# A change to a kernel

A Trainium2 kernel in raw Bass. Each change is traced through the code before it is run; then its result is given, and at the end why.

## The inputs

From the reference program:

~~~python
kernel_name = 'mk_flamingo_gated_d1_seqx_r4_1c35ac'
~~~

The reference program's inputs, by name, type and shape:

~~~text
x: float32 [32, 128, 512]
ctx_2048: float32 [32, 128, 512]
g_xattn: float32 [1]
g_ffn: float32 [1]
L0_xattn_Wq: float32 [512, 128]
L0_xattn_Wkv: float32 [1024, 128]
L0_xattn_Wout: float32 [128, 512]
L0_xattn_bout: float32 [128]
L0_ffn_w_gate: float32 [2048, 512]
L0_ffn_w_up: float32 [2048, 512]
L0_ffn_w_down: float32 [512, 2048]
~~~

## The kernel

This version passes the check below. Parts that the changes do not touch are left out, as marked.

~~~python
import concourse.bass as bass
from concourse import mybir
from contextlib import ExitStack
# ... lines 4 to 9 stand in the diff
def gated_cross_attention_and_bitlinear_ffn(
    nc, x, ctx, g_xattn, g_ffn, WqT, WkvT, WoutT, bout, w_gateT, w_upT, w_downT, hadamard, eye, y
):
    B, C, N = x.shape
    HID = WqT.shape[1]
    D = 64
    H = HID // D
    NP = H // 2
    NT = N // 128
    FF = w_gateT.shape[1]
    FC = FF // 128
    FS = FF // 512
    LN_EPS = 1e-5
    Q_EPS = 1e-5
# ... lines 24 to 26 left out
    with cm:
        def sb(name, shape, dt):
            return cm.enter_context(nc.sbuf_tensor(name, shape, dt))
        def pb(name, shape, dt):
            return cm.enter_context(nc.psum_tensor(name, shape, dt))
        def sem(name):
            return cm.enter_context(nc.semaphore(name))
        eye32 = sb("eye32", [128, 128], F32)
        eye16 = sb("eye16", [128, 128], F16)
        had16 = sb("had16", [128, 128], F16)
        ones32 = sb("ones32", [128, 128], F32)
        wqkv_hi = sb("wqkv_hi", [C, 3 * HID], F16)
# ... lines 39 to 56 stand in the diff
        a_mv = sb("a_mv", [128, 2], F32)
        a_rs = sb("a_rs", [128, 2], F32)
        xn = sb("xn", [128, N], F32)
# ... lines 60 to 73 stand in the diff
        xb = sb("xb", [128, N], F32)
        y1 = sb("y1", [128, N], F32)
        c_stat = sb("c_stat", [128, 6], F32)
        c_mv = sb("c_mv", [128, 2], F32)
# ... lines 78 to 83 left out
        th = sb("th", [128, 2, 512], F32)
        hb = sb("hb", [128, 2, FF], F32)
        hT = sb("hT", [128, 2, FF], F16)
        hq = hb[:, 0, 0:FF // 2].bitcast(F16)
        hqT = hT[:, 0, :].bitcast(BF16).rearrange("p (a t) -> p a t", a=FC)
        yo = z[:, 1, :]
        psA = pb("psA", [128, 2, 512], F32)
        psS = pb("psS", [128, 2, 512], F32)
# ... lines 92 to 117 stand in the diff
        o_free = sem("o_free")
        xb_done = sem("xb_done")
        c_chain = sem("c_chain")
        c_var, c_rstd = sem("c_var"), sem("c_rstd")
# ... lines 122 to 126 left out
        xq_scale = sem("xq_scale")
        th_done = sem("th_done")
        fly_v, fly_p = sem("fly_v"), sem("fly_p")
# ... lines 130 to 137 stand in the diff
        for h in range(H):
            O_ORDER.append(("pv", h))
            if h % 2 == 0 and h:
                O_ORDER.append(("oT", h // 2 - 1))
        O_ORDER += [("oT", NP - 1), ("out", 0)]
        O_USES = len(O_ORDER)
# ... lines 144 to 150 left out
        C_USES = len(C_ORDER)
# ... lines 152 to 155 left out
        FLY = 4
        def at(eng, s, per, n, k):
            v = n * per + k
            if isinstance(v, int):
                if v > 0:
                    eng.wait_ge(s, v)
                return
            eng.wait_ge(s, v)
        def before(u, uses):
            return (0, u - 2) if u >= 2 else (-1, max(v for v in range(uses) if v % 2 == u % 2))
        def o_use(name, i):
            return O_ORDER.index((name, i))
        def c_use(name, i):
            return C_ORDER.index((name, i))
        def c_free_count(u):
            if u == C_USES - 1:
                return y_done, 1, 1
# ... lines 173 to 231 stand in the diff
            o = hb[:, 1 - s % 2, :].rearrange("p (g two w) -> p g two w", two=2, w=w)
            return a, o
        def butterfly_waits(eng, n, s):
            if s == 0:
                at(eng, c_free_v, C_FREES_V, n, c_free_count(c_use("up", FS - 1))[2])
                at(eng, hq_done, 1, n, 0)
# ... lines 238 to 276 stand in the diff
                    heads = slice(4 * g + odd, 4 * g + odd + 3, 2)
                    own = slice(D * odd, D * odd + D)
                    for part, dst in ((2, k1[0:D, heads, :]), (3, k1[D:2 * D, heads, :]), (0, q1[0:D, heads, :]),
# ... lines 280 to 293 stand in the diff
            G = nc.gpsimd
            G.memset(minus_half[:], -0.5).then_inc(half_done, 1)
            G.memset(ln_eps[:], LN_EPS).then_inc(half_done, 1)
            pool.wait_ge(half_done, 2)
            def a_norm(n, par, _):
                at(pool, a_chain, A_CHAIN, n, 2)
                G.tensor_tensor(a_rs[:, 0:1], a_mv[:, 1:2], ln_eps[:], ALU.add).then_inc(a_var, 1)
# ... lines 301 to 307 stand in the diff
                G.tensor_tensor(c_hl[:, 1, :], ct[:], c_hl[:, 0, :], ALU.subtract).then_inc(a_lo, 1)
            def b_xb(n, par, _):
                at(pool, o_free, O_USES, n, 0)
                at(pool, x_in, 16, n, 16)
                G.tensor_tensor(xb[:], xt[:, par, :], bo[:, 1:2].to_broadcast([128, N]), ALU.add).then_inc(xb_done, 1)
            def c_norm(n, par, _):
                at(pool, c_chain, C_CHAIN, n, 2)
                G.tensor_tensor(c_rs[:, 0:1], c_mv[:, 1:2], ln_eps[:], ALU.add).then_inc(c_var, 1)
                at(pool, c_var, 1, n, 1)
                G.tensor_tensor(c_rs[:, 1:2], c_rs[:, 0:1], minus_half[:], ALU.pow).then_inc(c_rstd, 1)
                at(pool, c_chain, C_CHAIN, n, 3)
                at(pool, out_done, 16, n, 0)
                for stage in range(2):
# ... lines 321 to 325 left out
                    G.tensor_tensor(o[:, :, 0, :], a[:, :, 0, :], a[:, :, 1, :], ALU.add).then_inc(z_chain, 1)
                    G.tensor_tensor(o[:, :, 1, :], a[:, :, 0, :], a[:, :, 1, :], ALU.subtract).then_inc(z_chain, 1)
            def c_fly(n, par, s):
# ... lines 329 to 336 stand in the diff
            V.memset(ones32[:], 1.0).then_inc(ones_done, 1)
# ... lines 338 to 355 stand in the diff
            link(V.tensor_copy(wo_hi, wo_in))
# ... lines 357 to 383 stand in the diff
                at(dve, a_chain, A_CHAIN, n, 1)
                V.memset(idle[:], 0.0)
                V.bn_aggr(a_mv[:], a_stat[:]).then_inc(a_chain, 1)
                at(dve, a_rstd, 1, n, 1)
# ... lines 388 to 415 stand in the diff
                    return
                u = o_use("pv", h)
                at(dve, o_filled, O_USES, n, u + 1)
                o = psO[:, u % 2, 0:NT * (D + 1)].rearrange("p (t d) -> p t d", t=NT)
                at(dve, o_free, O_USES, n, u)
                V.reciprocal(rsum[:].unsqueeze(2), o[:, :, D:D + 1]).then_inc(o_rsum, 1)
# ... lines 422 to 424 left out
                V.tensor_tensor(O[:, :, h * D:(h + 1) * D], o[:, :, 0:D],
                                rsum[:].unsqueeze(2).to_broadcast([128, NT, D]), ALU.mult).then_inc(o_free, 1)
            def b_oT(n, par, p):
                at(dve, o_hi, NP, n, p + 1)
                V.tensor_tensor(OT[:, 1, p, :], psO[:, o_use("oT", p) % 2, :], OT[:, 0, p, :],
                                ALU.subtract).then_inc(o_free, 1)
            def b_out(n, par, _):
# ... lines 432 to 434 left out
                V.scalar_tensor_tensor(y1[:], psO[:, (O_USES - 1) % 2, :], tg[:, 0:1], xb[:], ALU.mult,
                                       ALU.add).then_inc(o_free, 1)
# ... lines 437 to 484 left out
            def c_hT(n, par, q):
                at(dve, c_hi, 1 + FS, n, 2 + q)
                fl = slice(512 * q, 512 * q + 512)
                V.tensor_tensor(hT[:, 1, fl], psC[:, c_use("hT", q) % 2, :], hT[:, 0, fl],
                                ALU.subtract).then_inc(c_free_v, 1)
            def c_had2(n, par, q):
                at(dve, c_free_a, C_FREES_A, n, c_free_count(c_use("had2", q))[2])
                V.tensor_reduce(cs[:, 8 + q:9 + q], hb[:, 1, 512 * q:512 * q + 512], AX.X, ALU.max,
                                apply_absolute_value=True).then_inc(f2_max, 1)
            def c_hq(n, par, _):
                at(dve, f2_max, FS, n, FS)
                V.tensor_reduce(cs[:, 0:1], cs[:, 8:8 + FS], AX.X, ALU.max).then_inc(c_chain, 1)
                at(dve, c_chain, C_CHAIN, n, 9)
                V.tensor_scalar(cs[:, 1:2], cs[:, 0:1], 128.0 ** -0.5, Q_EPS, ALU.mult, ALU.max).then_inc(c_chain, 1)
                at(dve, c_chain, C_CHAIN, n, 10)
                V.reciprocal(cs[:, 2:3], cs[:, 1:2]).then_inc(c_chain, 1)
                V.tensor_scalar(cs[:, 7:8], cs[:, 1:2], ws[:, 7:8], None, ALU.mult).then_inc(c_chain, 1)
                at(dve, c_chain, C_CHAIN, n, 12)
                V.tensor_scalar(cs[:, 3:4], cs[:, 2:3], 127.0, 128.0 ** -0.5, ALU.mult, ALU.mult).then_inc(c_chain, 1)
                at(dve, c_chain, C_CHAIN, n, 13)
                at(dve, c_filled, C_USES, n, 0)
                V.tensor_scalar(hq, hb[:, 1, :], cs[:, 3:4], MAGIC, ALU.mult, ALU.add).then_inc(hq_done, 1)
            def c_hqT(n, par, q):
                u = c_use("hqT", q)
                at(dve, c_filled, C_USES, n, u + 1)
                V.tensor_scalar(hqT[:, 4 * q:4 * q + 4, :].rearrange("p a t -> p (a t)"),
                                psC[:, u % 2, 0:256].bitcast(F16), MAGIC, None, ALU.subtract).then_inc(c_free_v, 1)
            def c_down(n, par, _):
                at(dve, c_filled, C_USES, n, C_USES)
# ... lines 514 to 520 stand in the diff
        def _(act):
            S = nc.scalar
# ... lines 523 to 549 stand in the diff
                at(act, o_filled, O_USES, n, 0)
                S.copy(OT[:, 0, p, :], psO[:, u % 2, :]).then_inc(o_hi, 1)
            def c_zT(n, par, _):
                at(act, c_filled, C_USES, n, c_use("zT", 0) + 1)
                S.copy(zT[:, 0, :], psC[:, c_use("zT", 0) % 2, :]).then_inc(c_hi, 1)
            def c_had(n, par, _):
# ... lines 556 to 558 left out
            def c_gu(n, par, s):
# ... lines 560 to 562 left out
                S.activation(th[:, 0, :], psC[:, g % 2, :], ACT.Tanh, scale=cs[:, 4:5]).then_inc(th_done, 1)
            def c_hT(n, par, q):
                u = c_use("hT", q)
                at(act, c_filled, C_USES, n, u + 1)
                S.copy(hT[:, 0, 512 * q:512 * q + 512], psC[:, u % 2, :]).then_inc(c_hi, 1)
            def c_had2(n, par, q):
# ... lines 569 to 575 stand in the diff
            mm = nc.tensor.matmul
            def split(out, a_hi, a_lo, b_hi, b_lo, first=True, last=True):
                mm(out, a_hi, b_hi, start=first, stop=False)
# ... lines 579 to 629 stand in the diff
            def b_s(n, par, hj):
                h, jt = hj
                use = h * NT + jt
                if jt == 0 and h % 4 == 0:
                    at(pe, heads_in[h // 4], 16 * 12, n, 16 * 12)
                    at(pe, max_in[h // 4], 16, n, 16)
                off, u = before(use, S_USES)
                at(pe, p_done, S_USES, n, off * S_USES + u + 1)
                keys = slice(128 * jt, 128 * jt + 128)
                mm(psS[:, use % 2, :], k1[:, h, keys], q1[:, h, :], start=True, stop=False)
                mm(psS[:, use % 2, :], k2[:, h, keys], q2[:, h, :], start=False, stop=True).then_inc(s_filled, 1)
            def b_pv(n, par, hi):
                h, it = hi
                use = o_use("pv", h)
# ... lines 644 to 655 stand in the diff
                use = o_use("oT", p)
                off, u = before(use, O_USES)
                at(pe, o_free, O_USES, n, max(u, o_use("pv", 2 * p + 1)) + 1)
                for it in range(NT):
                    last = nc.tensor.transpose(psO[:, use % 2, 128 * it:128 * it + 128],
                                               O[:, it, 128 * p:128 * p + 128], eye32[:])
                last.then_inc(o_filled, 1)
            def b_out(n, par, _):
                use = o_use("out", 0)
                at(pe, o_free, O_USES, n, use)
                for p in range(NP):
                    last = split(psO[:, use % 2, :], wout_hi[:, p, :], wout_lo[:, p, :], OT[:, 0, p, :],
                                 OT[:, 1, p, :], p == 0, p == NP - 1)
                last.then_inc(o_filled, 1)
            def c_bank(n, name, i):
                use = c_use(name, i)
                off, u = before(use, C_USES)
# ... lines 673 to 675 left out
            def c_zT(n, par, _):
                out = c_bank(n, "zT", 0)
                at(pe, z_chain, 4, n, 4)
                for b in range(NT):
                    last = nc.tensor.transpose(out[:, 128 * b:128 * b + 128], z[:, 0, 128 * b:128 * b + 128], eye32[:])
                last.then_inc(c_filled, 1)
# ... lines 682 to 684 left out
            def c_had(n, par, _):
                out = c_bank(n, "had", 0)
                at(pe, c_free_v, C_FREES_V, n, 1)
                for b in range(NT):
                    last = hadamard128(out[:, 128 * b:128 * b + 128], zT, 128 * b)
                last.then_inc(c_filled, 1)
            def c_xqT(n, par, _):
                out = c_bank(n, "xqT", 0)
                at(pe, c_free_a, C_FREES_A, n, 1)
                for b in range(NT):
                    last = nc.tensor.transpose(out[:, 64 * b:64 * b + 64].bitcast(F16), xq[:, 128 * b:128 * b + 128],
                                               eye16[:])
                last.then_inc(c_filled, 1)
            def c_gu(n, par, s):
                if s == 0:
# ... lines 700 to 705 stand in the diff
            def c_hT(n, par, q):
                out = c_bank(n, "hT", q)
                if q == 0:
                    at(pe, fly_v, FLY, n, FLY)
                    at(pe, fly_p, FLY, n, FLY)
                for b in range(4):
                    last = nc.tensor.transpose(out[:, 128 * b:128 * b + 128],
                                               hb[:, 0, 512 * q + 128 * b:512 * q + 128 * b + 128], eye32[:])
                last.then_inc(c_filled, 1)
            def c_had2(n, par, q):
                out = c_bank(n, "had2", q)
                at(pe, c_free_v, C_FREES_V, n, c_free_count(c_use("hT", q))[2])
                for b in range(4):
                    last = hadamard128(out[:, 128 * b:128 * b + 128], hT, 512 * q + 128 * b)
                last.then_inc(c_filled, 1)
            def c_hqT(n, par, q):
                out = c_bank(n, "hqT", q)
                at(pe, hq_done, 1, n, 1)
                for b in range(4):
                    last = nc.tensor.transpose(out[:, 64 * b:64 * b + 64].bitcast(F16),
                                               hq[:, 512 * q + 128 * b:512 * q + 128 * b + 128], eye16[:])
                last.then_inc(c_filled, 1)
# ... lines 728 to 737 stand in the diff
           L0_ffn_w_gate, L0_ffn_w_up, L0_ffn_w_down):
    import numpy as np
    import concourse.bacc as bacc
# ... lines 741 to 758 left out
~~~

## The check

Each version is built for the chip and then run in the instruction-level simulator with its race detector on. The run must end, and the outputs must be finite and agree with the reference within bounds. A version can fail by a data race, a semaphore race, a deadlock, NaN or inf, wrong values, a read of memory that it has not written, or a refusal by the build. The simulator fills memory that was never written with NaN and refuses most reads of bytes that still belong to an earlier tile.

## Change 1, to the kernel above

~~~diff
--- before.py
+++ after.py
@@ -4,6 +4,7 @@
 F32 = mybir.dt.float32
 F16 = mybir.dt.float16
 BF16 = mybir.dt.bfloat16
+F8 = mybir.dt.float8e4
 ALU = mybir.AluOpType
 ACT = mybir.ActivationFunctionType
 AX = mybir.AxisListType
@@ -39,18 +40,20 @@
         wqkv_lo = sb("wqkv_lo", [C, 3 * HID], F16)
         wout_hi = sb("wout_hi", [128, NP, C], F16)
         wout_lo = sb("wout_lo", [128, NP, C], F16)
-        wg_t = sb("wg_t", [128, NT, FF], BF16)
-        wu_t = sb("wu_t", [128, NT, FF], BF16)
-        wd_t = sb("wd_t", [128, FC, N], BF16)
+        wg_t = sb("wg_t", [128, NT, FF], F8)
+        wu_t = sb("wu_t", [128, NT, FF], F8)
+        wd_t = sb("wd_t", [128, FC, N], F8)
         gates = sb("gates", [128, 2], F32)
         tg = sb("tg", [128, 2], F32)
         bo = sb("bo", [128, 2], F32)
         ws = sb("ws", [128, 16], F32)
+        w_abs_sum = sb("w_abs_sum", [128, 4], F32)
         minus_half = sb("minus_half", [128, 1], F32)
         ln_eps = sb("ln_eps", [128, 1], F32)
         idle = sb("idle", [128, 1], F32)
         shift = sb("shift", [128, 1], F32)
         magic = sb("magic", [128, 1], F32)
+        w_seen = sb("w_seen", [128, 1], F32)
         xt = sb("xt", [128, 2, N], F32)
         ct = sb("ct", [128, N], F32)
         a_stat = sb("a_stat", [128, 6], F32)
@@ -60,14 +63,16 @@
         x_hl = sb("x_hl", [128, 2, N], F16)
         c_hl = sb("c_hl", [128, 2, N], F16)
         qk = sb("qk", [128, 4, NP, N], F16)
-        vt = sb("vt", [128, 2, NT, H, D + 1], F32)
+        v_hi = sb("v_hi", [128, 2, NT, H, D + 1], F16)
+        v_lo = sb("v_lo", [128, 2, NT, H, D], F16)
         neg_max = sb("neg_max", [128, H, NT], F16)
         max_row = sb("max_row", [4 * NT, 2, 128], F16)
         k1 = sb("k1", [128, H, N], F16)
         q1 = sb("q1", [128, H, N], F16)
         k2 = sb("k2", [D + 1, H, N], F16)
         q2 = sb("q2", [D + 1, H, N], F16)
-        P = sb("P", [128, 2, NT, N], F32)
+        P = sb("P", [128, 2, 2 * N], F32)
+        P_hl = sb("P_hl", [128, 2, 2, NT, N], F16)
         rsum = sb("rsum", [128, NT], F32)
         O = sb("O", [128, NT, HID], F32)
         OT = sb("OT", [128, 2, NP, N], F16)
@@ -92,26 +97,24 @@
         psO = pb("psO", [128, 2, 512], F32)
         psC = pb("psC", [128, 2, 512], F32)
         consts_in, attn_w_in = sem("consts_in"), sem("attn_w_in")
-        ffn_w_in = [sem("ffn_w_in_0"), sem("ffn_w_in_1")]
         had_copied = sem("had_copied")
         attn_w_split = sem("attn_w_split")
-        ternary_done = sem("ternary_done")
+        raw_in = [sem("raw_in_0"), sem("raw_in_1"), sem("raw_in_2")]
+        raw_summed, raw_rounded, abs_done = sem("raw_summed"), sem("raw_rounded"), sem("abs_done")
         w_chain = sem("w_chain")
         w_rowsum, w_sum = sem("w_rowsum"), sem("w_sum")
-        ones_done, tanh_done, w_ready, half_done = sem("ones_done"), sem("tanh_done"), sem("w_ready"), sem("half_done")
+        ones_done, tb_done, tanh_done, w_ready, half_done = sem("ones_done"), sem("tb_done"), sem("tanh_done"), sem("w_ready"), sem("half_done")
         x_in, ctx_in, out_done = sem("x_in"), sem("ctx_in"), sem("out_done")
         a_chain = sem("a_chain")
         a_var, a_rstd = sem("a_var"), sem("a_rstd")
         a_hi, a_lo = sem("a_hi"), sem("a_lo")
         a_filled = sem("a_filled")
         a_split_hi = sem("a_split_hi")
-        a_split = sem("a_split")
-        a_vcopy = sem("a_vcopy")
-        a_max_done = sem("a_max_done")
-        max_row_done = sem("max_row_done")
+        a_free = sem("a_free")
         heads_in, max_in = [sem("heads_in_0"), sem("heads_in_1")], [sem("max_in_0"), sem("max_in_1")]
         s_filled = sem("s_filled")
         p_done = sem("p_done")
+        p_hi, p_lo = sem("p_hi"), sem("p_lo")
         o_filled = sem("o_filled")
         o_rsum = sem("o_rsum")
         o_hi = sem("o_hi")
@@ -130,8 +133,16 @@
         f2_max = sem("f2_max")
         hq_scale, hq_done = sem("hq_scale"), sem("hq_done")
         y_done = sem("y_done")
-        sync_passed = sem("sync_passed")
-        A_USES = 3 * NT + H * NT + 2
+        passed, pe_passed = sem("passed"), sem("pe_passed")
+        A_ORDER = [("q", 0), ("k", 0)]
+        for p in range(NP):
+            between = {1: [("v", p)], 3: [("q", p + 1)], 5: [("k", p + 1)]} if p < NP - 1 else {1: [("v", p)]}
+            for i in range(2 * NT):
+                A_ORDER += [("max", 2 * NT * p + i)] + between.get(i, [])
+            if p == NP // 2:
+                A_ORDER.insert(len(A_ORDER) - 7, ("row", 0))
+        A_ORDER += [("row", 1)]
+        A_USES = len(A_ORDER)
         S_USES = H * NT
         HALF = H * NT // 2
         O_ORDER = []
@@ -173,59 +184,70 @@
             mine = C_ORDER[u][0] in SCALAR_FREES
             count = sum((name in SCALAR_FREES) == mine for name, _ in C_ORDER[:u + 1])
             return (c_free_a, C_FREES_A, count) if mine else (c_free_v, C_FREES_V, count)
-        def max_use(i):
-            return 3 * NT + i + (1 if i >= HALF + SM_LEAD else 0)
+        def a_use(name, i):
+            return A_ORDER.index((name, i))
+        LAST_PROJECTION = max(u for u, (name, _) in enumerate(A_ORDER) if name in "qkv")
         def max_head(i):
             return 2 * (i // (2 * NT)) + i % 2
         def max_tile(i):
             return i // 2 % NT
-        SM_LEAD = 2
-        ROW_USE = [3 * NT + HALF + SM_LEAD, A_USES - 1]
+        LOADS = [(m, piece) for m in range(3) for piece in (0, 1, 2, 3, 0)]
+        W_STEPS = [("w_load", 0), ("w_load", 1), ("w_load", 2)]
+        for m in range(3):
+            i = 5 * m
+            W_STEPS += [("w_abs", i), ("w_load", i + 3), ("w_abs", i + 1), ("w_abs", i + 2), ("w_abs", i + 3),
+                        ("w_scale", m)]
+            for j in range(1, 5):
+                W_STEPS += [("w_round", i + j)] + ([("w_load", i + j + 3)] if i + j + 3 < len(LOADS) else [])
+        W_STEPS.append(("w_ready", 0))
         TICKS = H * NT
+        PV_LAG = 6
         PLAN = [[] for _ in range(TICKS)]
         for k in range(TICKS):
             PLAN[k].append((0, "b_s", (k // NT, k % NT)))
-            if k >= NT:
-                h = k // NT - 1
-                PLAN[k].append((0, "b_pv", (h, k % NT)))
-                if k % NT == NT - 1 and h % 2 == 0 and h:
-                    PLAN[k].append((0, "b_oT", h // 2 - 1))
-            else:
-                PLAN[k].append((-1, "b_pv", (H - 1, k)))
-        PLAN[3].append((-1, "b_oT", NP - 1))
-        PLAN[6].append((0, "b_xb", 0))
-        PLAN[0].append((1, "a_load", 0))
+            j = (k - PV_LAG) % TICKS
+            offset = 0 if k >= PV_LAG else -1
+            PLAN[k].append((offset, "b_pv", (j // NT, j % NT)))
+            if j % NT == NT - 1 and j // NT % 2 == 0 and j // NT:
+                PLAN[k].append((offset, "b_oT", j // NT // 2 - 1))
+        PLAN[PV_LAG - 1].append((-1, "b_oT", NP - 1))
+        PLAN[PV_LAG].insert(1, (-1, "b_out", 0))
+        PLAN[4].append((0, "b_xb", 0))
+        PLAN[0].append((0, "a_heads", 1))
         PLAN[1].append((0, "a_maxrow", 1))
-        PLAN[2].append((1, "a_norm", 0))
-        PLAN[4][1:1] = [(1, "a_proj", 0), (1, "a_proj", 1), (-1, "b_out", 0)]
-        for i in range(2, 3 * NT):
-            PLAN[5 + (i - 2) * 7 // (3 * NT - 2)].append((1, "a_proj", i))
-        for i in range(H * NT):
-            PLAN[12 + i * 20 // (H * NT)].append((1, "a_max", i))
-            if i == HALF + SM_LEAD - 1:
-                PLAN[12 + i * 20 // (H * NT)].append((1, "a_maxrow", 0))
-        PLAN[23].append((1, "a_heads", 0))
-        PLAN[31].append((1, "a_heads", 1))
-        for k, name, i in ([(7, "c_norm", 0), (9, "c_zT", 0), (10, "c_had", 0), (12, "c_xqT", 0)]
-                           + [(13 + s, "c_gu", s) for s in range(FS)]
-                           + [(17 + s, "c_fly", s) for s in range(FLY)]
-                           + [(21, "c_hT", 0), (22, "c_hT", 1), (22, "c_had2", 0), (23, "c_hT", 2),
-                              (23, "c_had2", 1), (24, "c_hT", 3), (24, "c_had2", 2), (25, "c_had2", 3), (26, "c_hq", 0)]
-                           + [(28 + q // 2, "c_hqT", q) for q in range(FS)] + [(30, "c_down", 0)]):
-            PLAN[k].append((-1, name, i))
+        PLAN[8].append((2, "a_load", 0))
+        for i, (name, j) in enumerate(A_ORDER[:-1]):
+            step = {"max": "a_max", "row": "a_maxrow"}.get(name, "a_proj")
+            PLAN[2 + i * (TICKS - 2) // (A_USES - 1)].append((1, step, (name, j) if step == "a_proj" else j))
+        PLAN[17].append((1, "a_heads", 0))
+        PLAN[30].append((2, "a_norm", 0))
+        C_START = PV_LAG + 2
+        for k, name, i in ([(0, "c_norm", 0), (2, "c_zT", 0), (3, "c_had", 0), (5, "c_xqT", 0)]
+                           + [(6 + s, "c_gu", s) for s in range(FS)]
+                           + [(10 + s, "c_fly", s) for s in range(FLY)]
+                           + [(15, "c_hT", 0), (16, "c_hT", 1), (17, "c_had2", 0), (18, "c_hT", 2),
+                              (19, "c_had2", 1), (20, "c_hT", 3), (21, "c_had2", 2), (22, "c_had2", 3), (23, "c_hq", 0)]
+                           + [(25 + q, "c_hqT", q) for q in range(FS)] + [(29, "c_down", 0)]):
+            k += C_START
+            PLAN[k % TICKS].insert(len(PLAN[k % TICKS]), (-1 - k // TICKS, name, i))
         def run(eng, steps_of):
-            def iteration(t, parity, elements=None):
-                for tick in PLAN:
+            def iteration(t, parity, check):
+                for k, tick in enumerate(PLAN):
                     for offset, name, i in tick:
-                        if name in steps_of and (elements is None or 0 <= t + offset < B):
+                        if name in steps_of and (not check or 0 <= t + offset < B):
                             steps_of[name](t + offset, (parity + offset) % 2, i)
-            for t in (-1, 0, 1):
-                iteration(t, t % 2, B)
-            with eng.Fori(2, B - 2, 2) as t:
-                iteration(t, 0)
-                iteration(t + 1, 1)
-            for t in range(B - 2, B + 1):
-                iteration(t, t % 2, B)
+                    if check and t in (-1, 0):
+                        part = (t + 1) * TICKS + k
+                        for name, i in W_STEPS[part * len(W_STEPS) // (2 * TICKS):(part + 1) * len(W_STEPS) // (2 * TICKS)]:
+                            if name in steps_of:
+                                steps_of[name](i)
+            for t in range(-2, 4):
+                iteration(t, t % 2, True)
+            with eng.Fori(4, B - 3, 2) as t:
+                iteration(t, 0, False)
+                iteration(t + 1, 1, False)
+            for t in range(B - 2, B + 2):
+                iteration(t, t % 2, True)
         def butterfly(s):
             w = 128 << s
             a = hb[:, s % 2, :].rearrange("p (g two w) -> p g two w", two=2, w=w)
@@ -238,39 +260,55 @@
             else:
                 at(eng, fly_v, FLY, n, s)
                 at(eng, fly_p, FLY, n, s)
+        def projected(u):
+            return sum(name in "qkv" for name, _ in A_ORDER[:u + 1])
+        def halves_of(tile, par):
+            name, i = tile
+            if name == "v":
+                return v_hi[:, par, i, :, 0:D], v_lo[:, par, i, :, :]
+            part = 0 if name == "q" else 2
+            return qk[:, part, i, :], qk[:, part + 1, i, :]
+        def shaped_as(dst, bank):
+            return bank if len(dst.shape) == 2 else bank.rearrange("p (h d) -> p h d", h=H)
         block = cm.enter_context(nc.Block())
-        raw = [P[:, :, :, :].rearrange("p a b c -> p (a b c)"), hb[:, :, :].rearrange("p a b -> p (a b)")]
-        RAW = 2 * FF
+        attn_raw = P[:, :, :].rearrange("p a b -> p (a b)")
+        raw = [hb[:, 0, :], hb[:, 1, :], hT[:, :, :].rearrange("p a f -> p (a f)").bitcast(F32)]
+        raw_abs = P_hl[:, 0, 0, :, :].rearrange("p t i -> p (t i)")
+        w_below = th[:, :, :].rearrange("p a f -> p (a f)").bitcast(BF16)
         TERNARY = [(w_gateT, wg_t), (w_upT, wu_t), (w_downT, wd_t)]
+        def piece_of(w, m, piece):
+            kk = FF // TERNARY[m][1].shape[2]
+            return w[:, piece * kk:(piece + 1) * kk, :]
         @block.sync
         def _(sp):
-            for dst, src in ((eye32[:], eye), (hb[:, 0, 0:128], hadamard),
+            for dst, src in ((eye32[:], eye), (th[:, 0, 0:128], hadamard),
                              (gates[:, 0:1], g_xattn.unsqueeze(0).to_broadcast([128, 1])),
                              (gates[:, 1:2], g_ffn.unsqueeze(0).to_broadcast([128, 1])),
                              (bo[:, 0:1], bout.unsqueeze(1))):
                 sp.dma_start(dst, src).then_inc(consts_in, 16)
-            sp.dma_start(raw[0][:, 0:HID], WqT).then_inc(attn_w_in, 16)
-            sp.dma_start(raw[0][:, HID:3 * HID], WkvT).then_inc(attn_w_in, 16)
-            sp.dma_start(raw[0][:, 3 * HID:3 * HID + NP * C].rearrange("p (a c) -> p a c", a=NP),
+            sp.dma_start(attn_raw[:, 0:HID], WqT).then_inc(attn_w_in, 16)
+            sp.dma_start(attn_raw[:, HID:3 * HID], WkvT).then_inc(attn_w_in, 16)
+            sp.dma_start(attn_raw[:, 3 * HID:3 * HID + NP * C].rearrange("p (a c) -> p a c", a=NP),
                          WoutT.rearrange("(a p) c -> p a c", p=128)).then_inc(attn_w_in, 16)
-            for m, (w, t) in enumerate(TERNARY):
-                if m == 0:
-                    sp.wait_ge(attn_w_split, 1)
-                    sp.wait_ge(had_copied, 1)
-                else:
-                    sp.wait_ge(ternary_done, m)
-                kk = RAW // t.shape[2]
-                wv = w.rearrange("(a p) f -> p a f", p=128)
-                for piece in range(2):
-                    sp.dma_start(raw[piece].rearrange("p (a f) -> p a f", a=kk),
-                                 wv[:, piece * kk:(piece + 1) * kk, :]).then_inc(ffn_w_in[piece], 16)
+            def w_load(i):
+                m, piece = LOADS[i]
+                w, t = TERNARY[m]
+                if i >= 3:
+                    before_m, j = divmod(i - 3, 5)
+                    if j == 0:
+                        sp.wait_ge(raw_summed, before_m + 1)
+                    else:
+                        sp.wait_ge(raw_rounded, 4 * before_m + j)
+                sp.dma_start(raw[i % 3].rearrange("p (a f) -> p a f", f=t.shape[2]),
+                             piece_of(w.rearrange("(a p) f -> p a f", p=128), m, piece)).then_inc(raw_in[i % 3], 16)
             def a_load(n, par, _):
                 at(sp, xb_done, 1, n, -1)
                 sp.dma_start(xt[:, par, :], x[n]).then_inc(x_in, 16)
                 at(sp, a_lo, 2, n, 0)
                 sp.dma_start(ct[:], ctx[n]).then_inc(ctx_in, 16)
             def a_heads(n, par, g):
-                at(sp, a_split, 2 * NT, n, 2 * NT)
+                at(sp, a_free, A_USES, n, a_use("k", 2 * g + 1) + 1)
+                sp.sem_inc(passed, 1)
                 at(sp, s_filled, S_USES, n, (g + 1) * HALF - S_USES)
                 pairs = slice(g * NP // 2, (g + 1) * NP // 2)
                 for odd in range(2):
@@ -280,14 +318,14 @@
                                       (0, q1[D:2 * D, heads, :]), (2, k2[0:D, heads, :]), (1, q2[0:D, heads, :])):
                         sp.dma_start(dst, qk[own, part, pairs, :]).then_inc(heads_in[g], 16)
             def a_maxrow(n, par, g):
-                at(sp, max_row_done, 2, n, g + 1)
-                sp.sem_inc(sync_passed, 1)
+                at(sp, a_free, A_USES, n, a_use("row", g) + 1)
+                sp.sem_inc(passed, 1)
                 at(sp, s_filled, S_USES, n, (g + 1) * HALF - S_USES)
                 sp.dma_start(q2[D:D + 1, 4 * g:4 * g + 4, :], max_row[:, g, :]).then_inc(max_in[g], 16)
             def c_down(n, par, _):
                 at(sp, y_done, 1, n, 1)
                 sp.dma_start(y[n], yo).then_inc(out_done, 16)
-            run(sp, dict(a_load=a_load, a_heads=a_heads, a_maxrow=a_maxrow, c_down=c_down))
+            run(sp, dict(w_load=w_load, a_load=a_load, a_heads=a_heads, a_maxrow=a_maxrow, c_down=c_down))
             sp.wait_ge(out_done, 16 * B)
         @block.gpsimd
         def _(pool):
@@ -301,7 +339,7 @@
                 at(pool, a_var, 1, n, 1)
                 at(pool, a_hi, 3, n, 0)
                 G.tensor_tensor(a_rs[:, 1:2], a_rs[:, 0:1], minus_half[:], ALU.pow).then_inc(a_rstd, 1)
-                at(pool, a_filled, A_USES, n, 3 * NT - A_USES)
+                at(pool, a_filled, A_USES, n, LAST_PROJECTION + 1 - A_USES)
                 at(pool, a_hi, 3, n, 2)
                 G.tensor_tensor(x_hl[:, 1, :], xn[:], x_hl[:, 0, :], ALU.subtract).then_inc(a_lo, 1)
                 at(pool, a_hi, 3, n, 3)
@@ -329,8 +367,19 @@
                 butterfly_waits(pool, n, s)
                 a, o = butterfly(s)
                 G.tensor_tensor(o[:, :, 1, :], a[:, :, 0, :], a[:, :, 1, :], ALU.subtract).then_inc(fly_p, 1)
-            pool.wait_ge(w_ready, 1)
-            run(pool, dict(a_norm=a_norm, b_xb=b_xb, c_norm=c_norm, c_fly=c_fly))
+            def b_s(n, par, hj):
+                h, jt = hj
+                if jt % 2 == 0:
+                    return
+                c = (h * NT + jt) // 2
+                off, last = (0, h - 2) if h >= 2 else (-1, H + h - 2)
+                at(pool, o_filled, O_USES, n, off * O_USES + o_use("pv", last) + 1)
+                at(pool, p_hi, S_USES // 2, n, c + 1)
+                part = slice(jt - 1, jt + 1)
+                G.tensor_tensor(P_hl[:, h % 2, 1, part, :], P[:, c % 2, :].rearrange("p (t i) -> p t i", t=2),
+                                P_hl[:, h % 2, 0, part, :], ALU.subtract).then_inc(p_lo, 1)
+            pool.wait_ge(tb_done, 1)
+            run(pool, dict(b_s=b_s, a_norm=a_norm, b_xb=b_xb, c_norm=c_norm, c_fly=c_fly))
         @block.vector
         def _(dve):
             V = nc.vector
@@ -338,18 +387,18 @@
             V.memset(shift[:], EXP_SHIFT).then_inc(ones_done, 1)
             V.memset(magic[:], MAGIC).then_inc(ones_done, 1)
             V.memset(k2[D:D + 1, :, :], 1.0).then_inc(ones_done, 1)
-            V.memset(vt[:, :, :, :, D:D + 1].rearrange("p a t h o -> p (a t h) o"), 1.0).then_inc(ones_done, 1)
+            V.memset(v_hi[:, :, :, :, D:D + 1].rearrange("p a t h o -> p (a t h) o"), 1.0).then_inc(ones_done, 1)
             dve.wait_ge(consts_in, 16 * 5)
             V.tensor_copy(eye16[:], eye32[:]).then_inc(ones_done, 1)
-            V.tensor_copy(had16[:], hb[:, 0, 0:128]).then_inc(had_copied, 1)
+            V.tensor_copy(had16[:], th[:, 0, 0:128]).then_inc(had_copied, 1)
             links = [0]
             def link(ins):
                 links[0] += 1
                 ins.then_inc(w_chain, 1)
                 dve.wait_ge(w_chain, links[0])
             dve.wait_ge(attn_w_in, 16 * 3)
-            w_in = raw[0][:, 0:3 * HID]
-            wo_in = raw[0][:, 3 * HID:3 * HID + NP * C]
+            w_in = attn_raw[:, 0:3 * HID]
+            wo_in = attn_raw[:, 3 * HID:3 * HID + NP * C]
             wo_hi = wout_hi[:, :, :].rearrange("p a c -> p (a c)")
             wo_lo = wout_lo[:, :, :].rearrange("p a c -> p (a c)")
             link(V.tensor_copy(wqkv_hi[:], w_in))
@@ -357,27 +406,28 @@
             link(V.tensor_tensor(wqkv_lo[:], w_in, wqkv_hi[:], ALU.subtract))
             V.tensor_tensor(wo_lo, wo_in, wo_hi, ALU.subtract).then_inc(attn_w_split, 1)
             dve.wait_ge(tanh_done, 1)
-            link(V.tensor_tensor(bo[:, 1:2], bo[:, 0:1], tg[:, 0:1], ALU.mult))
-            below = k1[:, :, :].rearrange("p a f -> p (a f)").bitcast(BF16)
-            for m, (w, t) in enumerate(TERNARY):
-                kk = RAW // t.shape[2]
-                for piece in range(2):
-                    dve.wait_ge(ffn_w_in[piece], 16 * (m + 1))
-                    link(V.tensor_reduce(ws[:, 8 + piece:9 + piece], raw[piece], AX.X, ALU.add,
-                                         apply_absolute_value=True))
-                V.tensor_tensor(ws[:, 10:11], ws[:, 8:9], ws[:, 9:10], ALU.add).then_inc(w_rowsum, 1)
+            V.tensor_tensor(bo[:, 1:2], bo[:, 0:1], tg[:, 0:1], ALU.mult).then_inc(tb_done, 1)
+            dve.wait_ge(tb_done, 1)
+            dve.wait_ge(had_copied, 1)
+            def w_scale(m):
+                dve.wait_ge(abs_done, 4 * (m + 1))
+                V.tensor_reduce(ws[:, 12:13], w_abs_sum[:], AX.X, ALU.add).then_inc(w_rowsum, 1)
                 dve.wait_ge(w_sum, m + 1)
-                link(V.tensor_scalar(ws[:, m:m + 1], psO[:, 0, 0:1], 1.0 / (N * FF), Q_EPS, ALU.mult, ALU.max))
-                link(V.reciprocal(ws[:, 4 + m:5 + m], ws[:, m:m + 1]))
-                for piece in range(2):
-                    above = t[:, piece * kk:(piece + 1) * kk, :].rearrange("p a f -> p (a f)")
-                    link(V.tensor_scalar(above, raw[piece], ws[:, 4 + m:5 + m], 0.5, ALU.mult, ALU.is_gt))
-                    link(V.tensor_scalar(below, raw[piece], ws[:, 4 + m:5 + m], -0.5, ALU.mult, ALU.is_lt))
-                    link(V.tensor_tensor(above, above, below, ALU.subtract))
-                V.tensor_copy(ws[:, 11:12], ws[:, m:m + 1]).then_inc(ternary_done, 1)
-            link(V.tensor_scalar(ws[:, 4:7], ws[:, 0:3], 1.0 / 127.0, None, ALU.mult))
-            V.tensor_tensor(ws[:, 7:8], ws[:, 6:7], tg[:, 1:2], ALU.mult).then_inc(w_ready, 1)
-            dve.wait_ge(w_ready, 1)
+                link(V.tensor_scalar(ws[:, m:m + 1], psC[:, 0, 0:1], 1.0 / (N * FF), Q_EPS, ALU.mult, ALU.max))
+                link(V.tensor_scalar(ws[:, 4 + m:5 + m], ws[:, m:m + 1], 0.5, None, ALU.mult))
+                link(V.tensor_scalar(ws[:, 8 + m:9 + m], ws[:, m:m + 1], -0.5, None, ALU.mult))
+            def w_round(i):
+                m, piece = LOADS[i]
+                t = piece_of(TERNARY[m][1], m, piece).rearrange("p a f -> p (a f)")
+                dve.wait_ge(raw_in[i % 3], 16 * (i // 3 + 1))
+                link(V.tensor_scalar(w_below, raw[i % 3], ws[:, 8 + m:9 + m], None, ALU.is_lt))
+                V.scalar_tensor_tensor(t, raw[i % 3], ws[:, 4 + m:5 + m], w_below, ALU.is_gt,
+                                       ALU.subtract, saturate=False).then_inc(raw_rounded, 1)
+                dve.wait_ge(raw_rounded, 4 * m + i % 5)
+            def w_finish(_):
+                link(V.tensor_scalar(ws[:, 4:7], ws[:, 0:3], 1.0 / 127.0, None, ALU.mult))
+                V.tensor_tensor(ws[:, 7:8], ws[:, 6:7], tg[:, 1:2], ALU.mult).then_inc(w_ready, 1)
+                dve.wait_ge(w_ready, 1)
             def a_norm(n, par, _):
                 at(dve, x_in, 16, n, 16)
                 V.bn_stats(a_stat[:], xt[:, par, :]).then_inc(a_chain, 1)
@@ -388,28 +438,27 @@
                 V.tensor_scalar(xn[:], xt[:, par, :], a_mv[:, 0:1], a_rs[:, 1:2], ALU.subtract,
                                 ALU.mult).then_inc(a_hi, 1)
                 at(dve, a_hi, 3, n, 1)
-                at(dve, a_filled, A_USES, n, 3 * NT - A_USES)
+                at(dve, a_filled, A_USES, n, LAST_PROJECTION + 1 - A_USES)
                 V.tensor_copy(x_hl[:, 0, :], xn[:]).then_inc(a_hi, 1)
                 at(dve, ctx_in, 16, n, 16)
                 V.tensor_copy(c_hl[:, 0, :], ct[:]).then_inc(a_hi, 1)
-            def a_proj(n, par, i):
-                if i < 2 * NT:
-                    lo, p = (1, i) if i < NT else (3, i - NT)
-                    at(dve, a_split_hi, 2 * NT, n, i + 1)
-                    V.tensor_tensor(qk[:, lo, p, :], psA[:, i % 2, :], qk[:, lo - 1, p, :],
-                                    ALU.subtract).then_inc(a_split, 1)
+            def a_proj(n, par, tile):
+                u = A_ORDER.index(tile)
+                at(dve, a_split_hi, 3 * NT, n, projected(u))
+                hi, lo = halves_of(tile, par)
+                V.tensor_tensor(lo, shaped_as(lo, psA[:, u % 2, :]), hi, ALU.subtract).then_inc(a_free, 1)
             def a_max(n, par, i):
-                h, it, u = max_head(i), max_tile(i), max_use(i)
+                h, it, u = max_head(i), max_tile(i), a_use("max", i)
                 if i % HALF == 0:
-                    at(dve, a_filled, A_USES, n, ROW_USE[i // HALF] + 1 - A_USES)
+                    at(dve, a_filled, A_USES, n, a_use("row", i // HALF) + 1 - A_USES)
                 at(dve, a_filled, A_USES, n, u + 1)
                 V.tensor_reduce(neg_max[:, h, it:it + 1], psA[:, u % 2, :], AX.X, ALU.max,
-                                negate=True).then_inc(a_max_done, 1)
+                                negate=True).then_inc(a_free, 1)
             def a_maxrow(n, par, g):
-                u = ROW_USE[g]
+                u = a_use("row", g)
                 at(dve, a_filled, A_USES, n, u + 1)
                 at(dve, max_in[g], 16, n, 0)
-                V.tensor_copy(max_row[:, g, :], psA[0:4 * NT, u % 2, 0:64].bitcast(F16)).then_inc(max_row_done, 1)
+                V.tensor_copy(max_row[:, g, :], psA[0:4 * NT, u % 2, 0:64].bitcast(F16)).then_inc(a_free, 1)
             def b_pv(n, par, hi):
                 h, it = hi
                 if it != NT - 1:
@@ -514,7 +563,7 @@
                 at(dve, out_done, 16, n, 0)
                 V.scalar_tensor_tensor(yo, psC[:, (C_USES - 1) % 2, :], cs[:, 7:8], y1[:], ALU.mult,
                                        ALU.add).then_inc(y_done, 1)
-            run(dve, dict(a_norm=a_norm, a_proj=a_proj, a_max=a_max, a_maxrow=a_maxrow, b_pv=b_pv, b_oT=b_oT,
+            run(dve, dict(w_scale=w_scale, w_round=w_round, w_ready=w_finish, a_norm=a_norm, a_proj=a_proj, a_max=a_max, a_maxrow=a_maxrow, b_pv=b_pv, b_oT=b_oT,
                           b_out=b_out, c_norm=c_norm, c_zT=c_zT, c_had=c_had, c_xqT=c_xqT, c_gu=c_gu, c_fly=c_fly,
                           c_hT=c_hT, c_had2=c_had2, c_hq=c_hq, c_hqT=c_hqT, c_down=c_down))
         @block.scalar
@@ -523,27 +572,43 @@
             act.wait_ge(consts_in, 16 * 5)
             S.activation(tg[:], gates[:], ACT.Tanh).then_inc(tanh_done, 1)
             act.wait_ge(ones_done, 6)
-            def a_proj(n, par, i):
-                at(act, a_filled, A_USES, n, i + 1)
-                if i < 2 * NT:
-                    hi, p = (0, i) if i < NT else (2, i - NT)
-                    if i == 0:
-                        at(act, heads_in[0], 16 * 12, n, 0)
-                        at(act, heads_in[1], 16 * 12, n, 0)
-                        at(act, a_filled, A_USES, n, 0)
-                    S.copy(qk[:, hi, p, :], psA[:, i % 2, :]).then_inc(a_split_hi, 1)
-                else:
+            def w_abs(i):
+                m, piece = LOADS[i]
+                act.wait_ge(raw_in[i % 3], 16 * (i // 3 + 1))
+                if piece == 0:
+                    act.wait_ge(had_copied, 1)
+                    if m:
+                        act.wait_ge(w_rowsum, m)
+                S.activation(raw_abs[:], raw[i % 3], ACT.Abs, accum_out=w_abs_sum[:, piece:piece + 1]).then_inc(abs_done, 1)
+                act.wait_ge(abs_done, 4 * m + piece + 1)
+                if piece == 0:
+                    S.copy(w_seen[:], w_abs_sum[:, 0:1]).then_inc(raw_summed, 1)
+            def a_proj(n, par, tile):
+                u = A_ORDER.index(tile)
+                at(act, a_filled, A_USES, n, u + 1)
+                name, i = tile
+                if name == "q":
+                    if i % 2 == 0:
+                        at(act, heads_in[i // 2], 16 * 12, n, 0)
+                elif name == "v" and i == 0:
                     at(act, o_filled, O_USES, n, o_use("pv", H - 1) + 1 - 2 * O_USES)
-                    S.copy(vt[:, par, i - 2 * NT, :, 0:D],
-                           psA[:, i % 2, :].rearrange("p (h d) -> p h d", h=H)).then_inc(a_vcopy, 1)
+                hi, _ = halves_of(tile, par)
+                S.copy(hi, shaped_as(hi, psA[:, u % 2, :])).then_inc(a_split_hi, 1)
             def b_s(n, par, hj):
                 h, jt = hj
                 u = h * NT + jt
+                c = u // 2
                 at(act, s_filled, S_USES, n, u + 1)
-                if jt == 0:
+                if jt % 2 == 0:
+                    at(act, p_lo, S_USES // 2, n, c - 1)
+                S.activation(P[:, c % 2, (jt % 2) * N:(jt % 2 + 1) * N], psS[:, u % 2, :], ACT.Exp,
+                             bias=shift[:]).then_inc(p_done, 1)
+                if jt % 2:
                     off, last = (0, h - 2) if h >= 2 else (-1, H + h - 2)
                     at(act, o_filled, O_USES, n, off * O_USES + o_use("pv", last) + 1)
-                S.activation(P[:, h % 2, jt, :], psS[:, u % 2, :], ACT.Exp, bias=shift[:]).then_inc(p_done, 1)
+                    at(act, p_done, S_USES, n, u + 1)
+                    S.copy(P_hl[:, h % 2, 0, jt - 1:jt + 1, :],
+                           P[:, c % 2, :].rearrange("p (t i) -> p t i", t=2)).then_inc(p_hi, 1)
             def b_oT(n, par, p):
                 u = o_use("oT", p)
                 at(act, o_filled, O_USES, n, u + 1)
@@ -569,7 +634,8 @@
                 u = c_use("had2", q)
                 at(act, c_filled, C_USES, n, u + 1)
                 S.copy(hb[:, 1, 512 * q:512 * q + 512], psC[:, u % 2, :]).then_inc(c_free_a, 1)
-            run(act, dict(a_proj=a_proj, b_s=b_s, b_oT=b_oT, c_zT=c_zT, c_had=c_had, c_gu=c_gu, c_hT=c_hT,
+            act.wait_ge(attn_w_split, 1)
+            run(act, dict(w_abs=w_abs, a_proj=a_proj, b_s=b_s, b_oT=b_oT, c_zT=c_zT, c_had=c_had, c_gu=c_gu, c_hT=c_hT,
                           c_had2=c_had2))
         @block.tensor
         def _(pe):
@@ -579,51 +645,44 @@
                 mm(out, a_lo, b_hi, start=False, stop=False)
                 return mm(out, a_hi, b_lo, start=False, stop=last)
             pe.wait_ge(ones_done, 6)
-            for m in range(len(TERNARY)):
+            pe.wait_ge(attn_w_split, 1)
+            def w_scale(m):
                 pe.wait_ge(w_rowsum, m + 1)
-                mm(psO[:, 0, 0:1], ones32[:], ws[:, 10:11], start=True, stop=True).then_inc(w_sum, 1)
-            pe.wait_ge(w_ready, 1)
-            def a_proj(n, par, i):
-                off, u = before(i, A_USES)
-                if i < 2:
-                    if u == ROW_USE[1]:
-                        at(pe, max_row_done, 2, n, 0)
-                    else:
-                        at(pe, a_max_done, H * NT, n, 0)
-                elif u < 2 * NT:
-                    at(pe, a_split, 2 * NT, n, u + 1)
-                else:
-                    at(pe, a_vcopy, NT, n, u - 2 * NT + 1)
-                out = psA[:, i % 2, :]
-                if i == 0:
+                mm(psC[:, 0, 0:1], ones32[:], ws[:, 12:13], start=True, stop=True).then_inc(w_sum, 1)
+            def w_finish(_):
+                pe.wait_ge(w_ready, 1)
+            def a_bank(n, use):
+                off, u = before(use, A_USES)
+                at(pe, a_free, A_USES, n, off * A_USES + u + 1)
+                return psA[:, use % 2, :]
+            def a_proj(n, par, tile):
+                use = A_ORDER.index(tile)
+                out = a_bank(n, use)
+                if use == 0:
                     at(pe, a_hi, 3, n, 3)
                     at(pe, a_lo, 2, n, 2)
-                if i < 2 * NT:
-                    cols = slice(128 * i, 128 * i + 128)
-                    s = x_hl if i < NT else c_hl
-                    split(out, wqkv_hi[:, cols], wqkv_lo[:, cols], s[:, 0, :], s[:, 1, :]).then_inc(a_filled, 1)
+                name, i = tile
+                cols = slice(128 * i, 128 * i + 128)
+                if name == "v":
+                    v = slice(2 * HID, 3 * HID)
+                    last = split(out, c_hl[:, 0, cols], c_hl[:, 1, cols], wqkv_hi[:, v], wqkv_lo[:, v])
                 else:
-                    keys = slice(128 * (i - 2 * NT), 128 * (i - 2 * NT) + 128)
-                    v = slice(2 * HID, 3 * HID)
-                    split(out, c_hl[:, 0, keys], c_hl[:, 1, keys], wqkv_hi[:, v], wqkv_lo[:, v]).then_inc(a_filled, 1)
+                    w = slice(cols.start + HID * (name == "k"), cols.stop + HID * (name == "k"))
+                    of = x_hl if name == "q" else c_hl
+                    last = split(out, wqkv_hi[:, w], wqkv_lo[:, w], of[:, 0, :], of[:, 1, :])
+                last.then_inc(a_filled, 1)
             def a_max(n, par, i):
-                h, it, use = max_head(i), max_tile(i), max_use(i)
-                off, u = before(use, A_USES)
-                if u < 3 * NT:
-                    at(pe, a_vcopy, NT, n, u - 2 * NT + 1)
-                elif u == ROW_USE[0]:
-                    at(pe, max_row_done, 2, n, 1)
-                else:
-                    at(pe, a_max_done, H * NT, n, [max_use(j) for j in range(H * NT)].index(u) + 1)
-                if i == 0:
-                    at(pe, a_split, 2 * NT, n, 2 * NT)
+                h, it, use = max_head(i), max_tile(i), a_use("max", i)
+                out = a_bank(n, use)
+                if i % (2 * NT) == 0:
+                    at(pe, a_split_hi, 3 * NT, n, projected(a_use("k", h // 2)))
                 rows = slice(D * (h % 2), D * (h % 2) + D)
-                mm(psA[:, use % 2, :], qk[rows, 0, h // 2, 128 * it:128 * it + 128], qk[rows, 2, h // 2, :],
+                mm(out, qk[rows, 0, h // 2, 128 * it:128 * it + 128], qk[rows, 2, h // 2, :],
                    start=True, stop=True).then_inc(a_filled, 1)
             def a_maxrow(n, par, g):
-                use = ROW_USE[g]
-                done = [j for j in range(H * NT) if max_use(j) < use and (max_use(j) % 2 == use % 2 or j < (g + 1) * HALF)]
-                at(pe, a_max_done, H * NT, n, max(done) + 1)
+                use = a_use("row", g)
+                a_bank(n, use)
+                at(pe, a_free, A_USES, n, a_use("max", (g + 1) * HALF - 1) + 1)
                 nc.tensor.transpose(psA[0:4 * NT, use % 2, 0:64].bitcast(F16),
                                     neg_max[:, 4 * g:4 * g + 4, :].rearrange("p h t -> p (h t)"),
                                     eye16[:]).then_inc(a_filled, 1)
@@ -644,12 +703,14 @@
                 if it == 0:
                     off, u = before(use, O_USES)
                     at(pe, o_free, O_USES, n, off * O_USES + u + 1)
-                    at(pe, p_done, S_USES, n, (h + 1) * NT)
-                    at(pe, a_vcopy, NT, n, NT)
+                    at(pe, p_lo, S_USES // 2, n, (h + 1) * NT // 2)
+                    at(pe, a_free, A_USES, n, a_use("v", NT - 1) + 1)
                 out = psO[:, use % 2, it * (D + 1):(it + 1) * (D + 1)]
                 for jt in range(NT):
-                    last = mm(out, P[:, h % 2, jt, 128 * it:128 * it + 128], vt[:, par, jt, h, :],
-                              start=jt == 0, stop=jt == NT - 1)
+                    hi, lo = (P_hl[:, h % 2, half, jt, 128 * it:128 * it + 128] for half in range(2))
+                    mm(out, hi, v_hi[:, par, jt, h, :], start=jt == 0, stop=False)
+                    mm(out[:, 0:D], hi, v_lo[:, par, jt, h, :], start=False, stop=False)
+                    last = mm(out, lo, v_hi[:, par, jt, h, :], start=False, stop=jt == NT - 1)
                 if it == NT - 1:
                     last.then_inc(o_filled, 1)
             def b_oT(n, par, p):
@@ -700,6 +761,7 @@
                     at(pe, c_free_v, C_FREES_V, n, c_free_count(c_use("xqT", 0))[2])
                 for name, w in (("gate", wg_t), ("up", wu_t)):
                     out = c_bank(n, name, s)
+                    pe.sem_inc(pe_passed, 1)
                     for b in range(NT):
                         last = mm(out, xqT[:, b, :], w[:, b, 512 * s:512 * s + 512], start=b == 0, stop=b == NT - 1)
                     last.then_inc(c_filled, 1)
@@ -728,10 +790,11 @@
             def c_down(n, par, _):
                 out = c_bank(n, "down", 0)
                 at(pe, c_free_v, C_FREES_V, n, c_free_count(c_use("hqT", FS - 1))[2])
+                pe.sem_inc(pe_passed, 1)
                 for c in range(FC):
                     last = mm(out, hqT[:, c, :], wd_t[:, c, :], start=c == 0, stop=c == FC - 1)
                 last.then_inc(c_filled, 1)
-            run(pe, dict(a_proj=a_proj, a_max=a_max, a_maxrow=a_maxrow, b_s=b_s, b_pv=b_pv, b_oT=b_oT, b_out=b_out,
+            run(pe, dict(w_scale=w_scale, w_ready=w_finish, a_proj=a_proj, a_max=a_max, a_maxrow=a_maxrow, b_s=b_s, b_pv=b_pv, b_oT=b_oT, b_out=b_out,
                          c_zT=c_zT, c_had=c_had, c_xqT=c_xqT, c_gu=c_gu, c_hT=c_hT, c_had2=c_had2, c_hqT=c_hqT,
                          c_down=c_down))
 def kernel(x, ctx_2048, g_xattn, g_ffn, L0_xattn_Wq, L0_xattn_Wkv, L0_xattn_Wout, L0_xattn_bout,
~~~

### Trace

Step 1. The hunks, in order.
- `F8` is added. `wg_t`, `wu_t`, `wd_t` go from BF16 to F8. `w_abs_sum` and `w_seen` are new.
- `vt` becomes `v_hi`/`v_lo`. `P` becomes [128, 2, 2N] F32, and `P_hl` [128, 2, 2, NT, N] F16 is new.
- Semaphores: `raw_in`, `raw_summed`, `raw_rounded`, `abs_done`, `tb_done`, `a_free`, `p_hi`, `p_lo`, `passed`, `pe_passed` come in. `ffn_w_in`, `ternary_done`, `a_split`, `a_vcopy`, `a_max_done`, `max_row_done`, `sync_passed` go.
- `A_ORDER` replaces the arithmetic numbering of `psA` uses. `LOADS` and `W_STEPS` interleave weight preparation. `PLAN` is rebuilt with `PV_LAG` 6, and `run` peels t = -2..3.
- Raw areas become `hb[:, 0]`, `hb[:, 1]`, `hT`. `raw_abs` lies over `P_hl[:, 0, 0]`, `w_below` over `th`.
- SP gets `w_load` and new waits. Pool gets `b_s`, subtracting into `P_hl` lo. DVE gets `w_scale`, `w_round`, `w_finish` and an `a_free` counter. ACT gets `w_abs` and a split `b_s`. PE gets `w_scale` into `psC`, `a_bank`, and a three-term `b_pv`.

Step 2. Shapes. The schedule and groups give H = 8, NP = 4, NT = 4, N = 512, FS = 4, FF = 2048, TICKS = 32. `attn_raw` holds 2048 floats, and 3*512 + 4*128 = 2048 fits with C = 128. Each raw piece is 2048 floats per partition; `hT` is 2*2048*2 B = 8192 B, the same. `w_below` is `th`, 4096 B, or 2048 BF16. Weights shrink by 24 KiB while P plus `P_hl` grows by 8 KiB, so space is no concern.

Step 3. Loop bounds. For even B, t = -2..3, then pairs 4..B-3, then B-2..B+1. Offsets run from -2 to 2, so n in the loop lies within 2..B-1. Nothing is skipped or repeated.

Step 4. `psA` order. A_USES = 2 + 32 + 4 + 3 + 3 + 2 = 46. Row 0 is inserted seven from the end of the p = 2 block, after max 18, and all of max 0..15 precede it. `a_bank` waits for use u-2 through `a_free`, which DVE increments once per use in A_ORDER order. For u = 0 it waits for use 44 of the previous n. These counts close.

Step 5. Could attention deadlock? At tick 4h+1 ACT waits for pv(h-2), whose last matmul PE issues in that tick after b_s(h, 1). PE's b_s(h, 1) needs only the `p_done` of use 4h-1. pv(h-2) needs `p_lo` 2(h-1), produced earlier. The chain advances. `b_out` comes at tick 6 before pv(0, 0), after the oT at tick 5, matching O_ORDER.

Step 6. Weight steps. Counting W_STEPS: 3 loads, then 14 for m = 0, 14 for m = 1, 11 for m = 2, then `w_ready`: 43 in all, spread over 64 parts. Load i waits for the last use of piece i-3, by `raw_summed` or `raw_rounded`; for load 3 that is `raw_summed` 1, from w_abs(0) just before it. `psC` is used for sums, and PE waits `w_ready` in t = 0, before c_zT of n = 0 at t = 1. That closes both the loads and the bank.

Step 7. The scratch of `w_abs`: `raw_abs = P_hl[:, 0, 0, :, :]`, the high half for even heads, all four key tiles. `S.activation(raw_abs[:], raw[i % 3], ACT.Abs, ...)` writes all 2048 elements. Does any `w_abs` run once attention of n = 0 has begun? b_s has offset 0, so n = 0 runs at t = 0, and weight steps run for `t in (-1, 0)`.
Index j falls in the first part p with (p+1)*43 >= (j+1)*64.
- m = 1: w_abs at indices 17, 19, 20, 21. Index 20 is in part 31, t = -1. Index 21 is in part 32, t = 0 tick 0, before the first `P_hl` copy at tick 1. These are harmless.
- m = 2: w_abs at indices 31, 33, 34, 35, so parts 47, 50, 52, 53: t = 0, ticks 15, 18, 20, 21.

Step 8. What is live there? Head 2 uses `P_hl[:, 0]`; its copies come at ticks 9 and 11, and PE reads it in pv(2, 0..3) at ticks 14..17. ACT at tick 15 runs b_s(3, 3), which waits `s_filled` 16 and `o_filled` for pv(1), then w_abs(10). PE issues b_s(3, 3) before pv(2, 1) in tick 15, so `s_filled` 16 does not cover pv(2, 1..3). The waits in w_abs(10) are `raw_in[1]` at 64, `had_copied` and `w_rowsum` 2. Load 10 depends on `raw_rounded` 6, a DVE step of about tick 6. `w_rowsum` 2 is older still. None follows the PE reads, so ACT's write and PE's reads of `P_hl[:, 0, 0]` are unordered.

Step 9. Head 4. b_s(4, 1) at tick 17 copies tiles 0 and 1 into `P_hl[:, 0, 0]` and increments `p_hi` to 9. Pool then reads those bytes. ACT at tick 18 runs b_s(4, 2), which waits `p_lo` for c - 1 = 8, not 9, and then w_abs(11) overwrites the same bytes. Pool's ninth subtraction may still be reading: a second unordered pair. Even on a lucky schedule, tiles 0 and 1 of the high half now hold |weight| values before pv(4) at ticks 22..25, so attention of n = 0 would also be wrong. Ticks 20 and 21 overwrite again, all four tiles this time. The `abs_done` wait orders only ACT with itself.

Step 10. Remaining places. `v_lo` has D columns and the ones column sits only in `v_hi`; the middle matmul covers `out[:, 0:D]` with start=False, while the start and stop matmuls cover D+1 columns. `P_hl` lo is written by Pool from SBUF only, which is legal. `w_round` yields 1, 0 or -1, exact in fp8. The Trainium skill does not say whether a BF16 moving operand may meet an fp8 one, or the reverse; nothing printed refuses it.

Step 11. Weighing. The overlay of `raw_abs` on `P_hl` while weight steps run into t = 0 is a definite fault. Missing ordering is present on every schedule and is met at ticks 15..18 of the first attention iteration, before any output is compared. Wrong values would follow from the same overlay, but later. The forecast is a data race on `P_hl[:, 0, 0]` between ACT's `w_abs` and the reads by PE or Pool.

Verdict before the run: it fails with a data race (chance of passing: 5 in 100).

### Result

The version failed with a data race.

~~~text
RaceCondition: Single-core race (core 0)
WRITE(P_hl) without proper synchronization with prior op READ(P_hl) which is PE instruction #248, but this WRITE is only synchronized with PE instructions through #246.
Prior Instruction I-6446 :  PE Matmult out=[dt.float32@psO_set+65:[[1024, 128], [1, 64]]] in=[dt.float16@v_lo_set+128:[[4096, 128], [1, 64]], dt.float16@P_hl_set+128:[[8192, 128], [1, 128]]] start_tensor_calc=False stop_tensor_calc=False tile_size=(128, 128) tile_position=(0, 0) 
Current Instruction I-4193 : ACT Activation wait:S[w_rowsum]>=2 out=[dt.float16@P_hl_set:[[8192, 128], [1, 2048]], dt.float32@w_abs_sum_set:[[4, 128], [1, 1]]] in=[dt.float32@hb_set+2048:[[4096, 128], [1, 2048]], 0, 1, 0] func=ActivationFunctionType.Abs  update:S[abs_done]++1
~~~

## Trying a fix

Steps 7 and 8 found this: in the message `WRITE(P_hl)` is the `w_abs` activation behind `w_rowsum` 2, ordered through PE #246 only, against PE read #248, a `v_lo` matmul of `b_pv`. The repair supplies scratch with no second user: `raw_abs` becomes its own [128, FF] F16 tensor.

~~~diff
--- before.py
+++ after.py
@@ -49,4 +49,5 @@
         ws = sb("ws", [128, 16], F32)
         w_abs_sum = sb("w_abs_sum", [128, 4], F32)
+        raw_abs = sb("raw_abs", [128, FF], F16)
         minus_half = sb("minus_half", [128, 1], F32)
         ln_eps = sb("ln_eps", [128, 1], F32)
@@ -274,5 +275,4 @@
         attn_raw = P[:, :, :].rearrange("p a b -> p (a b)")
         raw = [hb[:, 0, :], hb[:, 1, :], hT[:, :, :].rearrange("p a f -> p (a f)").bitcast(F32)]
-        raw_abs = P_hl[:, 0, 0, :, :].rearrange("p t i -> p (t i)")
         w_below = th[:, :, :].rearrange("p a f -> p (a f)").bitcast(BF16)
         TERNARY = [(w_gateT, wg_t), (w_upT, wu_t), (w_downT, wd_t)]
~~~

Only ACT writes `raw_abs` now, each time after its own `abs_done` wait, and nothing reads it, so the pairs on `P_hl` with PE and Pool vanish. It takes 4 KiB per partition, while the change freed about 16 KiB net. `hb`, `hT` and `th` stay free of attention work until `w_ready`. The remaining risk is a second fault after the first attention ticks, which the early stop would have hidden; the recount found none. Chance of passing: 86 in 100.

The patched version passed the check.

The run confirms that the race is gone and that no second fault hid behind it in the simulator; the patched version was not run on a chip. The patch cures the fault and adds no wait: the `w_abs` output no longer shares bytes with attention. It keeps the spread `W_STEPS` and gives up 4 KiB per partition of the space that the change freed.

## Why change 1 failed

The rule that decides the case is on the architecture page of the Trainium skill: engines run in parallel and order only through semaphores. A discarded output is still a write. Before the change the staging also lay over attention buffers, `P` and `k1`, but every attention stage that touches them stood behind `w_ready`.

A chip would be harmed: w_abs(11) at tick 18 replaces tiles 0 and 1 of head 4's high half, and no later copy restores them before pv(4) at ticks 22 to 25. This replacement holds on every schedule, since pv(4) waits for `p_lo` 10, which follows ACT's copy at tick 19. If Pool's ninth subtraction read only the replaced bytes, its low half would nearly make up for them. But ACT waits for `p_lo` 9 at tick 20, so the writes at ticks 20 and 21 change tiles 0 and 1 again after that subtraction. No wait orders these two writes before the reads of pv(4, 0). The wait for `p_done` 23 in b_s(6, 0) orders both before pv(4, 2) and pv(4, 3), which therefore read weight values on every schedule.

The trace in hindsight. The forecast was right. Steps 7 and 8 decided it: parts 47, 50, 52 and 53 recount correctly, and step 8 names the pair that was reported, w_abs(10) against pv(2, 1). The second pair in step 9, w_abs(11) against Pool's ninth subtraction, and the overwriting of head 4 follow from the code, but no run shows them; the patched version has neither, since `raw_abs` no longer touches `P_hl`. Step 10 left the mix of BF16 and fp8 matmul operands open; the patched version keeps it, so build and simulator accept it, which settles nothing about the chip.

To carry over. When setup work is spread into the ticks of a running pipeline, compute the tick of each setup step and check every scratch overlay, even one whose contents are discarded, against the buffer's live reads and writes around that tick. Then name the wait that orders each pair on different engines, because a tick orders nothing between engines.
